# A change to a kernel

A Trainium2 kernel in raw Bass. Each change is traced through the code before it is run; then its result is given, and at the end why.

## The inputs

From the reference program:

~~~python
kernel_name = 'mk_conv_seq_d1_conv_nchw512_r2_243efe'
_drawn_inputs = setup_inputs
def setup_inputs(seed: int=0):
    np.random.seed(seed)
    _w = jnp.asarray
    def _rec_inputs():
        import jax
        import jax.numpy as jnp
        _gk = jax.random.key(seed)
        x = -9.26e-05 + 0.9999 * jax.random.normal(jax.random.fold_in(_gk, 1), (32, 256, 48, 48), jnp.float32)
        return x
    x = _rec_inputs()
    def _L0_conv_setup():
        import jax, jax.numpy as jnp
        import numpy as np
        G = 32
        EPS = 1e-05
        N_ITER = 10
        def isqrt_newton_schulz(A, num_iters):
            B, dim, _ = A.shape
            normA = jnp.linalg.norm(A.reshape(B, -1), axis=1)[:, None, None]
            Y = A / normA
            I = jnp.eye(dim, dtype=A.dtype)[None]
            Z = jnp.broadcast_to(I, A.shape)
            for _ in range(num_iters):
                T = 0.5 * (3.0 * I - Z @ Y)
                Y = Y @ T
                Z = T @ Z
            return Z / jnp.sqrt(normA)
        key = jax.random.key(seed)
        kx, kw, kb = jax.random.split(key, 3)
        x = jax.random.normal(kx, (32, 256, 48, 48), dtype=jnp.float32)
        weight1 = jnp.eye(G, dtype=jnp.float32)[None] + 0.01 * jax.random.normal(kw, (1, G, G), dtype=jnp.float32)
        bias1 = 0.01 * jax.random.normal(kb, (1, G, 1), dtype=jnp.float32)
        return {'x': x, 'weight1': weight1, 'bias1': bias1}
    _L0_conv_all = _L0_conv_setup()
    _L0_conv_in = {k: v for k, v in _L0_conv_all.items() if k in ('weight1', 'bias1')}
    del _L0_conv_all
    return {'x': x, 'L0_conv_weight1': _L0_conv_in['weight1'], 'L0_conv_bias1': _L0_conv_in['bias1']}
def setup_inputs(seed=0):
    import zlib
    import numpy as np
    out = dict(_drawn_inputs(seed))
    spreads = {}
    factors = {'L0_conv_bias1': 5.583}
    for name, (base, spread) in spreads.items():
        noise = np.random.default_rng([zlib.crc32(name.encode()), seed]).standard_normal(out[name].shape)
        drawn = base * np.exp(spread * noise) if base else spread * noise
        out[name] = jnp.asarray(drawn.astype(out[name].dtype))
    for name, factor in factors.items():
        out[name] = (out[name] * factor).astype(out[name].dtype)
    return out
~~~

## The kernel

This version passes the check below.

~~~python
from contextlib import ExitStack
import concourse.bass as bass
from concourse import mybir
FP32 = mybir.dt.float32
FP32R = mybir.dt.float32r
ALU = mybir.AluOpType
ACT = mybir.ActivationFunctionType
AX = mybir.AxisListType
IMAGES, CHANNELS, PIXELS = 32, 256, 48 * 48
G = 32
P = 128
BLOCKS = P // G
HALVES = CHANNELS // P
SAMPLES = CHANNELS // G * PIXELS
EPS = 1e-5
NEWTON = 10
PAIR = 2
PAIRS = IMAGES // PAIR
SLOTS = 8
PERIOD = SLOTS // PAIR
Q = PAIR * G
SHIFT_PIXELS = PIXELS // 2
PIECES = 3
PIECE = PIXELS // PIECES
IMAGE_PIECES = HALVES * PIECES
TILES = PIECE // G
TILE = G + 4
SHIFT_AT = 1
CENTRE_PARTS = 2
CENTRES = HALVES * CENTRE_PARTS
FILL = 2
BANK = 512
GATHER, NORM, NEXT_0 = 0, 1, 2
FOLD = NEXT_0 + 1 + 2 * (NEWTON - 1)
SPREAD = FOLD + 1
STEPS = SPREAD + 1
ASIDE = NEXT_0 + 8
EXTRA = [int(ASIDE <= t < ASIDE + 4) for t in range(STEPS)]
DVE_OPS = [m + e for m, e in zip([4, 5] + [1] * (STEPS - 3) + [2], EXTRA)]
DVE_TOTAL = sum(DVE_OPS)
PLACES = [1, 2] + list(range(4, STEPS + 2))
FLAT = PAIR * IMAGE_PIECES
STEP_AT = {place: t for t, place in enumerate(PLACES)}
assert PLACES[-1] == 2 * FLAT
def works(*places):
    return [[(w[0], *map(int, w[1:].split("."))) for w in place.split()] for place in places]
BULK = works("", "T1.0", "T1.1", "", "T1.2", "T1.3 T1.4",
             "T1.5", "T1.6", "T1.7", "T1.8", "T1.9 E0", "T1.10",
             "T1.11 T2.0", "T2.1", "T2.2", "T2.3", "T2.4", "T2.5",
             "T2.6", "T2.7", "T2.8", "T2.9", "E1", "T2.10 T2.11")
CENTRE_AT = (1, 2, 3, 4)
FILL_SCALAR = {(0, 0): [(2, "sum")], (0, 1): [(2, (0, 1))], (0, 2): [(2, (2, 3))], (0, 3): [(3, "sum")],
               (1, 0): [(3, (0,))], (1, 1): [(3, (1,))], (1, 2): [(3, (2,))], (1, 3): [(3, (3,))],
               (1, 4): [(4, "sum")], (1, 5): [(4, (0, 1))], (1, 6): [(4, (2,))], (1, 7): [(4, (3,)), (5, "sum")],
               (1, 10): [(5, (0, 1))], (1, 11): [(5, (2, 3))]}
FILL_SHIFT = {(0, 2): 1, (0, 7): 2, (1, 0): 3, (1, 5): 4, (1, 10): 5}
C_COV, C_REST, C_OUTER, C_NORM = 0, G, G + 4, 2 * G + 4
C_PRODUCT, C_NEXT, C_SPREAD, C_OFFSET = 0, G, 2 * Q, 0
def dve_after(step):
    return sum(DVE_OPS[:step + 1])
def dve_needed(step):
    return dve_after(step - 1) - EXTRA[step - 1]
def whiten(nc, x, weight, bias, out):
    x_v = x.rearrange("n (h p) a b -> n p h (a b)", h=HALVES)
    out_v = out.rearrange("n (h p) a b -> n p h (a b)", h=HALVES)
    ctx = ExitStack()
    with ctx:
        def sb(name, shape, dt=FP32):
            return ctx.enter_context(nc.sbuf_tensor(name, shape, dt))
        def pb(name, shape):
            return ctx.enter_context(nc.psum_tensor(name, shape, FP32))
        def sem(name):
            return ctx.enter_context(nc.semaphore(name))
        xs = [sb(f"image{i}", [P, HALVES, PIXELS]) for i in range(SLOTS)]
        xt = [sb(f"transposed{i}", [P, TILES, TILE]) for i in range(IMAGE_PIECES)]
        junk = sb("junk", [P, SHIFT_PIXELS], mybir.dt.bfloat16)
        eye = sb("eye", [P, P])
        eye_col = sb("eye_col", [P, G])
        mean_col = sb("mean_col", [P, G])
        shift_mat = sb("shift_mat", [P, P])
        blocks = sb("blocks", [P, BLOCKS, G])
        pick = sb("pick", [Q, PAIR, BLOCKS, G])
        eps_eye = sb("eps_eye", [Q, G])
        eye15 = sb("eye15", [Q, G])
        w_nat = sb("w_nat", [P, G])
        w_t = sb("w_t", [P, G])
        b_col = sb("b_col", [P, 1])
        shift_sum = sb("shift_sum", [P, 2])
        shift = sb("shift", [P, 2])
        stats = sb("stats", [P, 2, PAIR, G + 1])
        d_col = sb("d_col", [Q, 1])
        d_mask = sb("d_mask", [Q, PAIR])
        outer = sb("outer", [Q, G])
        cov = sb("cov", [Q, G])
        cov_sq = sb("cov_sq", [Q, G])
        col_all = sb("col", [P, 11])
        col = col_all[0:Q, :]
        yz = sb("yz", [Q, 2, G])
        t_mat = sb("t_mat", [Q, G])
        folded = sb("folded", [Q, BLOCKS, G])
        apply_w = sb("apply_w", [P, 2, PAIR, BLOCKS, G])
        y_bias = sb("y_bias", [P, 2, PAIR])
        credits = sb("credits", [P, 24])
        ROW, ROOT, RECIP, TWICE, HALF_RN, HALF_ROOT, RECIP2, QUOTIENT, RSQ = (col[:, i:i + 1] for i in range(9))
        cov_ps = pb("cov_ps", [P, 2, BANK])
        y_ps = pb("y_ps", [P, 2, 2, BANK])
        chain_ps = pb("chain_ps", [P, BANK])
        shift_ps = pb("shift_ps", [P, BANK])
        consts_in = sem("consts_in")
        first_in = sem("first_in")
        loaded = [[sem(f"loaded{i}_{h}") for h in range(HALVES)] for i in range(SLOTS)]
        stored = [[sem(f"stored{i}_{h}") for h in range(HALVES)] for i in range(SLOTS)]
        eye_ready = sem("eye_ready")
        setup_pool = sem("setup_pool")
        setup_dve = sem("setup_dve")
        shift_mat_ready = sem("shift_mat_ready")
        consts_ready = sem("consts_ready")
        summed = sem("summed")
        shift_ready = sem("shift_ready")
        shift_copied = sem("shift_copied")
        centred = sem("centred")
        transposed = sem("transposed")
        cov_done = sem("cov_done")
        cov_read = sem("cov_read")
        chain_pe = sem("chain_pe")
        chain_dve = sem("chain_dve")
        chain_act = sem("chain_act")
        y_done = sem("y_done")
        y_read = sem("y_read")
        block = ctx.enter_context(nc.Block())
        def exists(r, c):
            return not isinstance(r, int) or 0 <= c < PAIRS
        def image(r, c, i):
            return PAIR * PERIOD * r + PAIR * c + i
        def slot_of(c, i):
            return PAIR * (c % PERIOD) + i
        def later(c, i, d):
            return c + (i + d) // PAIR, (i + d) % PAIR
        def filling(r, c):
            return isinstance(r, int) and c < FILL
        def places(r, c):
            for f in range(FLAT):
                for m in range(2):
                    if f == 0 and m == 0:
                        t, pair = STEP_AT[2 * FLAT], c - 2
                    else:
                        t, pair = STEP_AT.get(2 * f + m), c - 1
                    yield f, m, t if exists(r, pair) else None, pair
        def output_at(c, f):
            pair, flat = (c - 2, f - 1) if f else (c - 3, FLAT - 1)
            return pair, flat // IMAGE_PIECES, flat % IMAGE_PIECES
        def phases(eng, phase):
            for c in range(PAIRS + 3):
                phase(0, c)
        def evenly(r, c):
            return isinstance(r, int) and c >= PAIRS
        def by_piece(r, c, i):
            return isinstance(r, int) and (c, i) == (PAIRS - 1, PAIR - 1)
        @block.sync
        def _(sp):
            for n in range(SLOTS):
                for h in range(HALVES):
                    a = 0
                    if n == h == 0:
                        a = SHIFT_PIXELS
                        sp.dma_start(xs[n][:, h, 0:a], x_v[n, :, h, 0:a]).then_inc(first_in, 16)
                    sp.dma_start(xs[n][:, h, a:], x_v[n, :, h, a:]).then_inc(loaded[n][h], 16)
                if n == PAIR - 1:
                    for b in range(BLOCKS):
                        sp.dma_start(w_nat[G * b:G * (b + 1), :], weight[0]).then_inc(consts_in, 16)
                        sp.dma_start(b_col[G * b:G * (b + 1), :], bias[0]).then_inc(consts_in, 16)
            for r in range(IMAGES // SLOTS - 1):
                for n in range(SLOTS):
                    for h in range(HALVES):
                        sp.wait_ge(stored[n][h], 16 * r + 16)
                        src = x_v[SLOTS * r + SLOTS + n, :, h, :]
                        sp.dma_start(xs[n][:, h, :], src).then_inc(loaded[n][h], 16)
        @block.gpsimd
        def _(pool):
            nc.gpsimd.memset(eye[:], 0.0).then_inc(setup_pool, 1)
            pool.wait_ge(setup_pool, 1)
            nc.gpsimd.affine_select(out=eye[:], in_=eye[:], compare_op=ALU.not_equal, fill=1.0, base=0,
                                    pattern=[[-1, P]], channel_multiplier=1).then_inc(eye_ready, 1)
        @block.scalar
        def _(act):
            def sum_shift(r, c, i):
                n = image(r, c, i)
                if isinstance(n, int) and n == 0:
                    act.wait_ge(first_in, 16)
                else:
                    act.wait_ge(loaded[slot_of(c, i)][0], 16 * (r + c // PERIOD) + 16)
                nc.scalar.activation(junk[:], xs[slot_of(c, i)][:, 0, 0:SHIFT_PIXELS], ACT.Identity,
                                     accum_out=shift_sum[:, i:i + 1]).then_inc(summed, 1)
            def centre(r, c, i, k):
                n = image(r, c, i)
                h, o = k // CENTRE_PARTS, k % CENTRE_PARTS * (PIXELS // CENTRE_PARTS)
                if k == 0:
                    act.wait_ge(shift_ready, n + 1)
                    nc.scalar.copy(shift[:, i:i + 1], shift_ps[:, 0:1]).then_inc(shift_copied, 1)
                    act.wait_ge(shift_copied, n + 1 + 1)
                part = xs[slot_of(c, i)][:, h, o:o + PIXELS // CENTRE_PARTS]
                if not (isinstance(n, int) and n == k == 0):
                    act.wait_ge(loaded[slot_of(c, i)][h], 16 * (r + c // PERIOD) + 16)
                nc.scalar.activation(part, part, ACT.Identity, bias=shift[:, i:i + 1]).then_inc(centred, 1)
            def output(r, c, i, q, even):
                m = IMAGE_PIECES * image(r, c, i) + q
                h, o = q // PIECES, q % PIECES * PIECE
                if i == 0 and q == 0:
                    act.wait_ge(chain_dve, DVE_TOTAL * (PERIOD * r + c) + DVE_TOTAL)
                act.wait_ge(y_done, m + 1)
                slot = xs[slot_of(c, i)]
                if even:
                    src = y_ps[:, q % 2, :, 0:PIECE // 2]
                    dst = slot[:, h, o:o + PIECE].rearrange("p (t s) -> p t s", t=2)
                else:
                    src = y_ps[:, q % 2].rearrange("p t s -> p (t s)")[:, 0:PIECE]
                    dst = slot[:, h, o:o + PIECE]
                nc.scalar.activation(dst, src, ACT.Identity,
                                     bias=y_bias[:, c % 2, i:i + 1]).then_inc(y_read, 1)
                if by_piece(r, c, i):
                    act.wait_ge(y_read, m + 1 + 2)
                    act.dma_start(out_v[image(r, c, i), :, h, o:o + PIECE], slot[:, h, o:o + PIECE]).then_inc(
                        stored[slot_of(c, i)][h], 16)
                elif q % PIECES == PIECES - 1:
                    act.wait_ge(y_read, m + 1 + 2)
                    n = image(r, c, i)
                    dst = out_v[n, :, h, :] if isinstance(n, int) else out_v[bass.ds(n, 1), :, h, :].rearrange("o p s -> p (o s)")
                    act.dma_start(dst, slot[:, h, :]).then_inc(stored[slot_of(c, i)][h], 16)
            def root(r, c, half):
                s = PERIOD * r + c
                if half:
                    act.wait_ge(chain_dve, DVE_TOTAL * s + dve_after(NORM))
                    nc.scalar.activation(HALF_ROOT, HALF_RN, ACT.Sqrt, scale=0.5).then_inc(chain_act, 1)
                else:
                    act.wait_ge(chain_pe, STEPS * s + NORM + 1)
                    nc.scalar.activation(ROOT, chain_ps[0:Q, C_NORM:C_NORM + 1], ACT.Sqrt).then_inc(chain_act, 1)
            def phase(r, c):
                for f in range(FLAT):
                    i, q = f // IMAGE_PIECES, f % IMAGE_PIECES
                    if f in (1, 2) and exists(r, c - 1):
                        root(r, c - 1, f == 2)
                    done = output_at(c, f)
                    if exists(r, done[0]):
                        output(r, *done, evenly(r, c))
                    ahead = later(c, i, 2)
                    if filling(r, c):
                        for n, what in FILL_SCALAR.get((c, f), []):
                            if what == "sum":
                                sum_shift(0, n // PAIR, n % PAIR)
                            else:
                                for k in what:
                                    centre(0, n // PAIR, n % PAIR, k)
                    elif exists(r, ahead[0]):
                        if q == 0:
                            sum_shift(r, *ahead)
                        for k, at in enumerate(CENTRE_AT):
                            if q == at:
                                centre(r, *ahead, k)
            for i in range(PAIR):
                sum_shift(0, 0, i)
                for k in range(CENTRES):
                    centre(0, 0, i, k)
            phases(act, phase)
            for n in range(SLOTS):
                for h in range(HALVES):
                    stores = IMAGES // SLOTS + (PIECES - 1 if n == SLOTS - 1 else 0)
                    act.wait_ge(stored[n][h], 16 * stores)
        @block.vector
        def _(dve):
            done = [0]
            def then(ins):
                done[0] += 1
                ins.then_inc(setup_dve, 1)
                dve.wait_ge(setup_dve, done[0])
            dve.wait_ge(eye_ready, 1)
            for b in range(BLOCKS):
                rows = slice(G * b, G * (b + 1))
                then(nc.vector.tensor_copy(eye_col[rows, :], eye[rows, rows]))
            for b in range(BLOCKS):
                then(nc.vector.tensor_scalar(shift_mat[:, G * b:G * (b + 1)], eye_col[:],
                                             -1.0 / (BLOCKS * SHIFT_PIXELS), None, ALU.mult))
            ahead = [shift_copied, shift_mat_ready] + [cov_read, y_read] * 2 + [cov_done] * IMAGE_PIECES
            for i, free in enumerate(ahead):
                nc.vector.memset(credits[:, i:i + 1], 0.0).then_inc(free, 1)
            for padded in (col_all, blocks):
                then(nc.vector.memset(padded[:], 0.0))
            for b in range(BLOCKS):
                then(nc.vector.memset(blocks[G * b:G * (b + 1), b, :], 1.0))
            for tiles in xt:
                then(nc.vector.memset(tiles[:, :, G:G + 1], 1.0))
            def transpose(r, c, i, k):
                q, part = k // 2, k % 2
                h, o = q // PIECES, q % PIECES
                a = PIECE // 2 * part
                of_half = PIECE * o + a
                if of_half % (PIXELS // CENTRE_PARTS) == 0:
                    dve.wait_ge(centred, CENTRES * image(r, c, i) + CENTRE_PARTS * h + of_half // (PIXELS // CENTRE_PARTS) + 1)
                if part == 0:
                    dve.wait_ge(cov_done, IMAGE_PIECES * image(r, c, i) + q + 1)
                dst = xt[q][:, TILES // 2 * part:TILES // 2 * (part + 1), 0:G]
                nc.vector.transpose(dst, xs[slot_of(c, i)][:, h, of_half:of_half + PIECE // 2]).then_inc(transposed, 1)
            def covariance_out(r, c, i):
                n = image(r, c, i)
                dve.wait_ge(cov_done, IMAGE_PIECES * (n + 1) + IMAGE_PIECES)
                nc.vector.tensor_copy(stats[:, c % 2, i, :], cov_ps[:, i, 0:G + 1]).then_inc(cov_read, 1)
            def diagonal(dst, src, n, rows, count):
                return nc.vector.tensor_tensor(
                    dst, src.unsqueeze(2).to_broadcast([rows, n, count, G]),
                    blocks[0:rows, 0:count, :].unsqueeze(1).to_broadcast([rows, n, count, G]), ALU.mult)
            def chain(r, c, t):
                s = PERIOD * r + c
                at = [dve_after(t - 1) if t else 0]
                dve.wait_ge(chain_pe, STEPS * s + t + 1)
                def link(ins):
                    at[0] += 1
                    ins.then_inc(chain_dve, 1)
                    dve.wait_ge(chain_dve, DVE_TOTAL * s + at[0])
                product = chain_ps[0:Q, C_PRODUCT:C_PRODUCT + G]
                following = chain_ps[0:Q, C_NEXT:C_NEXT + 2 * G].rearrange("p (m g) -> p m g", m=2)
                if t == GATHER:
                    link(nc.vector.tensor_copy(d_col[:], chain_ps[0:Q, C_REST:C_REST + 1]))
                    link(nc.vector.scalar_tensor_tensor(out=outer[:], in0=chain_ps[0:Q, C_OUTER:C_OUTER + G],
                                                        scalar=d_col[:, 0:1], in1=eps_eye[:],
                                                        op0=ALU.mult, op1=ALU.subtract))
                    link(nc.vector.scalar_tensor_tensor(out=cov[:], in0=chain_ps[0:Q, C_COV:C_COV + G], scalar=1.0,
                                                        in1=outer[:], op0=ALU.mult, op1=ALU.subtract))
                    link(nc.vector.scalar_tensor_tensor(out=cov_sq[:], in0=cov[:], scalar=1.0, in1=cov[:],
                                                        op0=ALU.mult, op1=ALU.mult, accum_out=ROW))
                elif t == NORM:
                    dve.wait_ge(chain_act, 2 * s + 1)
                    link(nc.vector.reciprocal(RECIP, ROOT))
                    link(nc.vector.scalar_tensor_tensor(out=TWICE, in0=chain_ps[0:Q, C_NORM:C_NORM + 1], scalar=RECIP,
                                                        in1=ROOT, op0=ALU.mult, op1=ALU.add))
                    link(nc.vector.reciprocal(HALF_RN, TWICE))
                    link(nc.vector.tensor_scalar(yz[:, 0, :], cov[:], HALF_RN, 2.0, ALU.mult, ALU.mult))
                    link(nc.vector.scalar_tensor_tensor(
                        out=yz[:, 1, :], in0=yz[:, 0, :], scalar=-0.5, in1=eye15[:], op0=ALU.mult, op1=ALU.add))
                elif t == NEXT_0:
                    link(nc.vector.tensor_copy(yz[:, 0, :], following[:, 0, :]))
                elif t < FOLD and (t - NEXT_0) % 2 == 1:
                    link(nc.vector.scalar_tensor_tensor(out=t_mat[:], in0=product, scalar=-0.5, in1=eye15[:],
                                                        op0=ALU.mult, op1=ALU.add))
                elif t < FOLD:
                    first = 1 if t == FOLD - 1 else 0
                    link(nc.vector.tensor_copy(yz[:, first:2], following[:, first:2]))
                elif t == FOLD:
                    link(nc.vector.tensor_scalar(
                        folded[:], chain_ps[0:Q, C_PRODUCT:C_PRODUCT + G].unsqueeze(1).to_broadcast([Q, BLOCKS, G]),
                        RSQ, None, ALU.mult))
                else:
                    if exists(r, c - 2):
                        dve.wait_ge(y_read, IMAGE_PIECES * image(r, c - 1, 0) + 2)
                    spread = chain_ps[:, C_SPREAD:C_SPREAD + PAIR * G].rearrange("p (i g) -> p i g", i=PAIR)
                    link(diagonal(apply_w[:, c % 2], spread, PAIR, P, BLOCKS))
                    link(nc.vector.tensor_scalar(y_bias[:, c % 2, :], chain_ps[:, C_OFFSET:C_OFFSET + PAIR], -1.0,
                                                 b_col[:, 0:1], ALU.mult, ALU.add))
                if t == ASIDE:
                    link(nc.vector.tensor_scalar(d_mask[:], blocks[0:Q, 0:PAIR, 0], d_col[:, 0:1], None, ALU.mult))
                elif t == ASIDE + 1:
                    dve.wait_ge(chain_act, 2 * s + 2)
                    link(nc.vector.reciprocal(RECIP2, HALF_ROOT))
                elif t == ASIDE + 2:
                    link(nc.vector.tensor_scalar(QUOTIENT, RECIP2, HALF_RN, 0.5, ALU.mult, ALU.mult))
                elif t == ASIDE + 3:
                    link(nc.vector.tensor_tensor(RSQ, QUOTIENT, HALF_ROOT, ALU.add))
            def phase(r, c):
                for f, m, t, pair in places(r, c):
                    if t is not None:
                        chain(r, pair, t)
                    for kind, n, *what in BULK[2 * f + m]:
                        target = later(c, 0, n)
                        if not exists(r, target[0]):
                            continue
                        if kind == "E":
                            covariance_out(r, *target)
                        else:
                            transpose(r, *target, *what)
            for k in range(2 * IMAGE_PIECES):
                transpose(0, 0, 0, k)
            then(nc.vector.tensor_scalar(mean_col[:], eye_col[:], 1.0 / SAMPLES, None, ALU.mult))
            then(nc.vector.tensor_scalar(eps_eye[:], eye_col[0:Q, :], EPS, None, ALU.mult))
            for b in range(BLOCKS):
                for i in range(PAIR):
                    then(nc.vector.tensor_copy(pick[:, i, b, :], eye[0:Q, G * i:G * (i + 1)]))
            then(nc.vector.tensor_scalar(eye15[:], eye_col[0:Q, :], 1.5, None, ALU.mult))
            dve.wait_ge(consts_in, 16 * 2 * BLOCKS)
            then(nc.vector.transpose(w_t[:], w_nat[:]))
            nc.vector.memset(credits[:, len(ahead):len(ahead) + 1], 0.0).then_inc(consts_ready, 1)
            phases(dve, phase)
        @block.tensor
        def _(pe):
            def shift_of(r, c, i):
                n = image(r, c, i)
                pe.wait_ge(summed, n + 1)
                pe.wait_ge(shift_copied, n + 1)
                nc.tensor.matmul(shift_ps[:, 0:1], shift_mat[:], shift_sum[:, i:i + 1],
                                 start=True, stop=True).then_inc(shift_ready, 1)
            def chain(r, c, t):
                s = PERIOD * r + c
                if t == GATHER:
                    pe.wait_ge(cov_read, PAIR * s + PAIR + 2)
                    if exists(r, c - 1):
                        pe.wait_ge(chain_dve, DVE_TOTAL * s)
                    for i in range(PAIR):
                        rows = slice(G * i, G * (i + 1))
                        sums = stats[:, c % 2, i, :]
                        nc.tensor.matmul(chain_ps[rows, C_COV:C_COV + G + 1], mean_col[:], sums, start=True, stop=True)
                        ins = nc.tensor.matmul(chain_ps[rows, C_OUTER:C_OUTER + G], sums[:, G:G + 1].to_broadcast([P, G]),
                                               mean_col[:], start=True, stop=True)
                    ins.then_inc(chain_pe, 1)
                    return
                pe.wait_ge(chain_dve, DVE_TOTAL * s + dve_needed(t))
                if t == NORM:
                    ins = nc.tensor.matmul(chain_ps[0:Q, C_NORM:C_NORM + 1], blocks[:, 0:PAIR, :].rearrange("p b g -> p (b g)"),
                                           col_all[:, 0:1], start=True, stop=True)
                elif t <= FOLD:
                    for i in range(PAIR):
                        rows = slice(G * i, G * (i + 1))
                        y, z, factor = yz[rows, 0, :], yz[rows, 1, :], t_mat[rows, :]
                        if t == NEXT_0:
                            ins = nc.tensor.matmul(chain_ps[rows, C_NEXT:C_NEXT + G], y, z, start=True, stop=True)
                        elif t == FOLD:
                            ins = nc.tensor.matmul(chain_ps[rows, C_PRODUCT:C_PRODUCT + G], z, w_t[rows, :], start=True, stop=True)
                        elif (t - NEXT_0) % 2 == 1:
                            ins = nc.tensor.matmul(chain_ps[rows, C_PRODUCT:C_PRODUCT + G], z, y, start=True, stop=True)
                        elif t == FOLD - 1:
                            ins = nc.tensor.matmul(chain_ps[rows, C_NEXT + G:C_NEXT + 2 * G], factor, z, start=True, stop=True)
                        else:
                            ins = nc.tensor.matmul(chain_ps[rows, C_NEXT:C_NEXT + 2 * G], factor,
                                                   yz[rows].rearrange("p m g -> p (m g)"), start=True, stop=True)
                else:
                    for i in range(PAIR):
                        at = C_SPREAD + G * i
                        nc.tensor.matmul(chain_ps[:, at:at + G], pick[:, i, :, :].rearrange("p b g -> p (b g)"),
                                         folded[:, 0, :], start=True, stop=True)
                    ins = nc.tensor.matmul(chain_ps[:, C_OFFSET:C_OFFSET + PAIR],
                                           folded[:].rearrange("p b g -> p (b g)"), d_mask[:],
                                           start=True, stop=True)
                ins.then_inc(chain_pe, 1)
            def covariance(r, c, i, q, part):
                n = image(r, c, i)
                if q == 0 and part == 0:
                    pe.wait_ge(cov_read, n + 1)
                pe.wait_ge(transposed, 2 * (IMAGE_PIECES * n + q) + 1 + part)
                for t in range(TILES // 2 * part, TILES // 2 * (part + 1)):
                    rows = slice(G * (t % BLOCKS), G * (t % BLOCKS + 1))
                    ins = nc.tensor.matmul(cov_ps[rows, i, 0:G + 1], xt[q][:, t, 0:G], xt[q][:, t, 0:G + 1],
                                           start=q == 0 and t < BLOCKS, stop=q == IMAGE_PIECES - 1 and t >= TILES - BLOCKS)
                if part == 1:
                    ins.then_inc(cov_done, 1)
            def output(r, c, i, q, part, even):
                if part == 0:
                    if i == 0 and q == 0:
                        pe.wait_ge(chain_dve, DVE_TOTAL * (PERIOD * r + c) + DVE_TOTAL)
                    pe.wait_ge(y_read, IMAGE_PIECES * image(r, c, i) + q + 1)
                h, o = q // PIECES, q % PIECES * PIECE
                bank = 1 - part
                a, z = BANK * bank, min(BANK * (bank + 1), PIECE)
                if even:
                    a, z = PIECE // 2 * bank, PIECE // 2 * (bank + 1)
                ins = nc.tensor.matmul(y_ps[:, q % 2, bank, 0:z - a], apply_w[:, c % 2, i, :, :].rearrange("p b g -> p (b g)"),
                                       xs[slot_of(c, i)][:, h, o + a:o + z], start=True, stop=True)
                if part == 1:
                    ins.then_inc(y_done, 1)
            def phase(r, c):
                for f, m, t, pair in places(r, c):
                    i, q = f // IMAGE_PIECES, f % IMAGE_PIECES
                    if exists(r, c):
                        covariance(r, c, i, q, m)
                    if m == 0 and filling(r, c) and (c, f) in FILL_SHIFT:
                        shift_of(0, FILL_SHIFT[c, f] // PAIR, FILL_SHIFT[c, f] % PAIR)
                    done = output_at(c, f)
                    if exists(r, done[0]):
                        output(r, *done, m, evenly(r, c))
                    if (c, f, m) == (1, 0, 0):
                        pe.wait_ge(consts_ready, 1)
                    if t is not None:
                        chain(r, pair, t)
                    ahead = later(c, i, 2)
                    if m == 1 and q == SHIFT_AT and exists(r, ahead[0]) and not filling(r, c):
                        shift_of(r, *ahead)
            pe.wait_ge(shift_mat_ready, 1)
            shift_of(0, 0, 0)
            phases(pe, phase)
def kernel(x, L0_conv_weight1, L0_conv_bias1):
    import numpy as np
    import concourse.bacc as bacc
    from concourse.bass_utils import run_bass_kernel_spmd
    nc = bacc.Bacc("TRN2", target_bir_lowering=False, num_devices=1)
    arrays = {"x": np.ascontiguousarray(x), "weight1": np.ascontiguousarray(L0_conv_weight1),
              "bias1": np.ascontiguousarray(L0_conv_bias1)}
    ins = [nc.dram_tensor(name, a.shape, mybir.dt.from_np(a.dtype), kind="ExternalInput").ap()
           for name, a in arrays.items()]
    out = nc.dram_tensor("y", arrays["x"].shape, FP32, kind="ExternalOutput").ap()
    whiten(nc, *ins, out)
    return run_bass_kernel_spmd(nc, [arrays], core_ids=[0]).results[0]["y"]
~~~

## The check

Each version is built for the chip and then run in the instruction-level simulator with its race detector on. The run must end, and the outputs must be finite and agree with the reference within bounds. A version can fail by a data race, a semaphore race, a deadlock, NaN or inf, wrong values, a read of memory that it has not written, or a refusal by the build. The simulator fills memory that was never written with NaN and refuses most reads of bytes that still belong to an earlier tile.

## Change 1, to the kernel above

~~~diff
--- before.py
+++ after.py
@@ -19,7 +19,7 @@
 SLOTS = 8
 PERIOD = SLOTS // PAIR
 Q = PAIR * G
-SHIFT_PIXELS = PIXELS // 2
+SHIFT_PIXELS = PIXELS // 8
 PIECES = 3
 PIECE = PIXELS // PIECES
 IMAGE_PIECES = HALVES * PIECES
@@ -437,17 +437,16 @@
                                            folded[:].rearrange("p b g -> p (b g)"), d_mask[:],
                                            start=True, stop=True)
                 ins.then_inc(chain_pe, 1)
-            def covariance(r, c, i, q, part):
+            def covariance(r, c, i, q):
                 n = image(r, c, i)
-                if q == 0 and part == 0:
+                if q == 0:
                     pe.wait_ge(cov_read, n + 1)
-                pe.wait_ge(transposed, 2 * (IMAGE_PIECES * n + q) + 1 + part)
-                for t in range(TILES // 2 * part, TILES // 2 * (part + 1)):
+                pe.wait_ge(transposed, 2 * (IMAGE_PIECES * n + q) + 2)
+                for t in range(TILES):
                     rows = slice(G * (t % BLOCKS), G * (t % BLOCKS + 1))
                     ins = nc.tensor.matmul(cov_ps[rows, i, 0:G + 1], xt[q][:, t, 0:G], xt[q][:, t, 0:G + 1],
                                            start=q == 0 and t < BLOCKS, stop=q == IMAGE_PIECES - 1 and t >= TILES - BLOCKS)
-                if part == 1:
-                    ins.then_inc(cov_done, 1)
+                ins.then_inc(cov_done, 1)
             def output(r, c, i, q, part, even):
                 if part == 0:
                     if i == 0 and q == 0:
@@ -465,13 +464,14 @@
             def phase(r, c):
                 for f, m, t, pair in places(r, c):
                     i, q = f // IMAGE_PIECES, f % IMAGE_PIECES
-                    if exists(r, c):
-                        covariance(r, c, i, q, m)
+                    if m == 0 and exists(r, c):
+                        covariance(r, c, i, q)
                     if m == 0 and filling(r, c) and (c, f) in FILL_SHIFT:
                         shift_of(0, FILL_SHIFT[c, f] // PAIR, FILL_SHIFT[c, f] % PAIR)
                     done = output_at(c, f)
-                    if exists(r, done[0]):
-                        output(r, *done, m, evenly(r, c))
+                    if m == 1 and exists(r, done[0]):
+                        output(r, *done, 0, evenly(r, c))
+                        output(r, *done, 1, evenly(r, c))
                     if (c, f, m) == (1, 0, 0):
                         pe.wait_ge(consts_ready, 1)
                     if t is not None:
~~~

### Trace

1. The diff, hunk by hunk.
 - Hunk 1: `SHIFT_PIXELS` goes from 1152 to 288. It sizes `junk`, the scale of `shift_mat`, the slice read by `sum_shift`, and the split point `a` of the first load, between `first_in` and `loaded[0][0]`.
 - Hunk 2: `covariance` loses `part`. It waits for both transposes of a piece, runs all 24 tiles, and increments `cov_done` once. It touches `cov_ps`, `xt`, `cov_read`, `transposed` and `cov_done`.
 - Hunk 3: PE `phase` calls `covariance` at m == 0 only, and both parts of `output` at m == 1. This touches the four `y_ps` banks, `y_done` and `y_read`.

2. Hunk 1, loads. For n == h == 0 the code has `a = SHIFT_PIXELS`, now 288. The first DMA writes `xs[0][:, 0, 0:288]` and raises `first_in`. The second writes `xs[0][:, 0, 288:2304]` and raises `loaded[0][0]`. Before the change the split was at 1152.

3. Hunk 1, the sum. `sum_shift(0, 0, 0)` does `act.wait_ge(first_in, 16)` and reads `[:, 0, 0:288]`. That range lies exactly inside the first DMA, so it is covered. `junk` is [128, 288] and the activation reads 288 elements, so the shapes agree. `shift_mat` holds -1/(4·288), matching 4 channels' blocks of 288 sums. For other images `sum_shift` waits on `loaded[..][0]`. The shift remains a mean estimate, and the covariance later subtracts `outer`, so its exact value matters only for rounding.

4. Hunk 1, first centring. Does `centre(0, 0, 0, 0)` still read only landed pixels? It has h = 0 and o = 0, and `part = xs[...][:, h, o:o + PIXELS // CENTRE_PARTS]` is `[:, 0, 0:1152]`, because `CENTRE_PARTS` is 2 and does not follow `SHIFT_PIXELS`. The wait is guarded by `if not (isinstance(n, int) and n == k == 0)`, so for n = 0, k = 0 no wait on `loaded[0][0]` is made. The activation reads and rewrites 0:1152 in place. Pixels 288:1152 belong to the second DMA, whose only completion signal is `loaded[0][0]`.

5. Could another wait close that indirectly?
 - Before this activation, ACT has waited on `first_in` >= 16, `shift_ready` >= 1 and `shift_copied` >= 2.
 - `shift_ready` comes from PE `shift_of(0, 0, 0)`, which waits on `shift_mat_ready`, `summed` >= 1 and `shift_copied` >= 1.
 - `summed` comes from the ACT sum, hence from `first_in` only. `shift_mat_ready` and the first `shift_copied` credit come from VectorE memsets that depend on `eye_ready`, hence on GpSimd alone.
 - None of these waits on `loaded[0][0]`.
 Both loads are issued from `sp`, first then second, and `first_in` belongs to the earlier one. The Trainium skill's DMA page says completion is not ordered by the issuing engine and that only the full semaphore increment shows the data has landed. Even FIFO order would say nothing about the later DMA here.

6. The first wait on `loaded[0][0]` in ACT is at k = 1, `centre(0, 0, 0, 1)`, after the k = 0 activation has been issued. It cannot order an earlier instruction. The k = 0 activation therefore overlaps a DMA write on 864 columns of all 128 partitions, both as a read and as a write. Size makes the overlap plausible in time too: the second DMA moves 128·2016·4 bytes, about 1 MiB, several microseconds, while the sum of 288 elements plus one matmul and one copy is short, although the VectorE setup may delay it.

7. Hunk 2, waits. For n = 0, q = 0 the wait is `transposed` >= 2, supplied by the two prelude transposes k = 0, 1. For n = 0, q = 5 it is 12, also prelude. For pair c, image 1, q = 5 the call is at f = 11, m = 0. T1.10 and T1.11 sit at `BULK` places 11 and 12, earlier than place 22. For image 0 of the next pair, T2.10 and T2.11 are at place 23 of the preceding phase. The supply is present each time.

8. Hunk 2, the reverse direction. VectorE `transpose` with part 0 waits `cov_done` >= 6n + q + 1, with six credits from the memsets. T1.2 (place 4) needs covariance of image (c, 0), q = 1, issued at f = 1, m = 0. T2.10 (place 23) needs image (c, 1), q = 5, issued at f = 11, m = 0. Its operands T1.10 and T1.11 precede it on VectorE, so no circle forms. `covariance_out` for E1 at place 22 needs the same covariance, now issued at m = 0, ahead of the chain step there.

9. Hunk 2, fill shifts. `FILL_SHIFT` (0, 2) gives shift 1 after covariance of image 0, q = 2, whose transposes are all in the prelude. (0, 7) gives shift 2 after image 1, q = 1, which needs T1.3 and so only image 1's centring, done in the ACT prelude after shift 1. No deadlock there. Start flags keep `q == 0 and t < BLOCKS`, one clear per quadrant, before any accumulation there.

10. Hunk 3. `output` at f = 1 for pair c - 2 waits for the full `chain_dve` total. That pair's last step is at f = 0, m = 0, earlier. At f = 0 the output of pair c - 3 now follows the spread of pair c - 2. VectorE there waits `y_read` >= 6·image(c - 3, 0) + 2, which is all of pair c - 4 past the two credits, so it does not need the moved output. ACT's root at f = 1 needs NORM, issued by PE at f = 1, m = 0, ahead of the f = 1 output. Both parts write separate banks behind one `y_read` wait, and `y_done` follows part 1.

11. Weighing. The reordering on PE holds. The certain fault is the first centring: `[:, 0, 288:1152]` is accessed by ScalarE with nothing ordering it against the DMA that fills it. That is missing on every schedule, and it comes near the start of the run. If the bytes had not landed, NaN could also be read, but the unordered pair itself is the primary fault. The forecast is a data race on `xs[0]`.

Verdict before the run: it fails with a data race (chance of passing: 3 in 100).

### Result

The version failed with a data race.

~~~text
RaceCondition: Single-core race (core 0)
READ(image0) without proper synchronization with prior op WRITE(image0) that updates loaded0_0 to 16, but this READ only waited on loaded0_0 >= 0. The prior op is SDMA packets on HWDGE queue of SP (qSPDynamicHW) engines 0,1,2,3,4,5,6,7,8,9,10,11,12,13,14,15 (#1 on engine 0).
Prior Instruction I-53 :  SP DMACopy out=[dt.float32@image0_set+288:[[4608, 128], [1, 2016]]] in=[dt.float32@x_set+288:[[2304, 128], [1, 2016]]] queue=qSPDynamicHW mode=Copy oob_is_err=True cce_op=AluOpType.bypass single_packet=False ant_dge_precooked=True  update:S[loaded0_0]+=16
Current Instruction I-187 : ACT Activation wait:S[shift_copied]>=2 out=[dt.float32@image0_set:[[4608, 128], [1, 1152]]] in=[dt.float32@image0_set:[[4608, 128], [1, 1152]], dt.float32@shift_set:[[2, 128], [1, 1]], 1, 0] func=ActivationFunctionType.Identity  update:S[centred]++1
~~~

## Trying a fix

Steps 4 to 6 found it: I-187 is `centre(0, 0, 0, 0)` on columns 0:1152, I-53 the load from 288, `loaded0_0` waited only to 0. A 288-column `first_in` no longer covers that centring; waiting on `loaded` there keeps the shorter first load.

~~~diff
--- before.py
+++ after.py
@@ -200,6 +200,5 @@
                     act.wait_ge(shift_copied, n + 1 + 1)
                 part = xs[slot_of(c, i)][:, h, o:o + PIXELS // CENTRE_PARTS]
-                if not (isinstance(n, int) and n == k == 0):
-                    act.wait_ge(loaded[slot_of(c, i)][h], 16 * (r + c // PERIOD) + 16)
+                act.wait_ge(loaded[slot_of(c, i)][h], 16 * (r + c // PERIOD) + 16)
                 nc.scalar.activation(part, part, ACT.Identity, bias=shift[:, i:i + 1]).then_inc(centred, 1)
             def output(r, c, i, q, even):
~~~

The k = 0 centring now waits for `loaded[0][0]` at 16, so columns 288:1152 have landed; columns 0:288 are covered by the earlier `first_in` wait. `sp` issues that load with no wait in front, and its next increment follows a store, so neither a deadlock nor a semaphore race follows. What remains is a fault hidden in the PE reordering, whose waits recount cleanly, or rounding from the 288-pixel shift, which should be small. Chance of passing: 94 in 100.

The patched version passed the check.

The run confirms that the k = 0 centring needed the `loaded[0][0]` wait; the patched version was not run on a chip. The patch cures the fault and keeps the change whole. It gives up one overlap: the first centring can no longer run beside the rest of the first load, and so waits for columns 1152:2304, which it does not touch. No run tested the PE hunks alone.

## Why change 1 failed

The rule comes from the Trainium skill's DMA page: an access that must come after a DMA's write is safe once it is ordered, by its own wait or through another engine's, after that DMA's full semaphore increment; an earlier DMA's semaphore says nothing about it.

Before the change the skipped wait was safe because `SHIFT_PIXELS` was `PIXELS // 2`, as many pixels as `PIXELS // CENTRE_PARTS`.

A chip could be harmed too (not run): ScalarE could read bytes not yet landed, or the DMA could later overwrite centred pixels with raw ones.

The trace in hindsight. Steps 4 to 6 decided it: the skipped wait, the search for an indirect order, and the overlap with the second load.

Step 9 has false words. It says that (0, 7) "needs T1.3 and so only image 1's centring". T1.2, which precedes T1.3 on VectorE, also waits `cov_done` >= 6·1 + 1 + 1 = 8; less six credits, that is two covariances of image 0, issued by f = 1. No deadlock follows, so its conclusion stands.

The patched version keeps the PE reordering, so its pass in the simulator bears out the conclusions of steps 7 to 10 for the check only.

To carry over. When a constant that sets a load's split point is changed, compare the bytes each semaphore now covers with every reader that relies on it, above all a reader whose own wait is skipped as a special case and whose extent comes from another constant.
